# LSTM residual followed by a demodulated linear residual

A Trainium2 kernel in raw Bass, and a series of changes to it. Each change is traced through the code, then its result is given.

The kernel handles 8 sequences of 256 time steps in 16 blocks of 16 steps. The tensor engine projects `x` through `wx_sb` one block ahead into the gate banks `ifg_ps` and `o_ps`. Each step after the first adds the recurrent product there, with `Wh` and the hidden state split into fp16 high and low parts. ScalarE applies the tanh functions, VectorE updates cell and hidden state, and GpSimd (VectorE for the last block) adds the residual, modulates by `ys_rep` and finishes with `demod`, while DMAs load `x` and store `out`. Five engine blocks run their own instruction streams, and semaphores such as `gates_ready`, `c_ready`, `hi_made` and `l1_ready` order every hand-over; the preparation computes the weight scale, the first step's gates from `cond` and the demodulation factor.

## The reference

~~~python
import numpy as np
import jax
import jax.numpy as jnp
def _softmax(x, axis=-1):
    return jax.nn.softmax(x, axis=axis)
def _gelu(x):
    return jax.nn.gelu(x, approximate=True)
def _silu(x):
    return jax.nn.silu(x)
def _sigmoid(x):
    return jax.nn.sigmoid(x)
def _layernorm(x, axis=-1, eps=1e-05):
    m = jnp.mean(x, axis=axis, keepdims=True)
    v = jnp.var(x, axis=axis, keepdims=True)
    return (x - m) / jnp.sqrt(v + eps)
def _scatter_add(tgt, idx, src, axis=0):
    return tgt.at[idx].add(src)
def _segment_sum(src, seg, n):
    return jax.ops.segment_sum(src, seg, n)
kernel_name = 'mk_cond_resid_d2_seqx_r4_9b525d'
def setup_inputs(seed: int=0):
    np.random.seed(seed)
    _w = jnp.asarray
    def _rec_inputs():
        import jax
        import jax.numpy as jnp
        _rk = jax.random.key(seed)
        x = -0.000125 + 0.9999 * jax.random.normal(jax.random.fold_in(_rk, 1), (8, 256, 256), jnp.float32)
        _lenS = 256 - jax.random.randint(jax.random.fold_in(_rk, 7), (8,), 0, max(1, 256 // 4) + 1, jnp.int32)
        _lenS2 = 256 - jax.random.randint(jax.random.fold_in(_rk, 8), (8,), 0, max(1, 256 // 4) + 1, jnp.int32)
        cond_1024 = -0.00493535 + 1.00056 * jax.random.normal(jax.random.fold_in(_rk, 11), (8, 256), jnp.float32)
        return (x, cond_1024)
    x, cond_1024 = _rec_inputs()
    def _L0_cond_setup():
        import jax, jax.numpy as jnp
        import numpy as np
        def _lstm(x, h0, Wx, Wh, b):
            H = h0.shape[1]
            xW = jnp.einsum('ntd,dk->ntk', x, Wx) + b
            c0 = jnp.zeros_like(h0)
            def step(carry, xw_t):
                prev_h, prev_c = carry
                a = xw_t + prev_h @ Wh
                i = jax.nn.sigmoid(a[:, :H])
                f = jax.nn.sigmoid(a[:, H:2 * H])
                o = jax.nn.sigmoid(a[:, 2 * H:3 * H])
                g = jnp.tanh(a[:, 3 * H:])
                next_c = f * prev_c + i * g
                next_h = o * jnp.tanh(next_c)
                return ((next_h, next_c), next_h)
            _, hs = jax.lax.scan(step, (h0, c0), jnp.swapaxes(xW, 0, 1))
            return jnp.swapaxes(hs, 0, 1)
        key = jax.random.key(seed)
        k_x, k_h0, k_wx, k_wh = jax.random.split(key, 4)
        N, T, D, H = (64, 128, 256, 256)
        x = jax.random.normal(k_x, (N, T, D), dtype=jnp.float32)
        h0 = jax.random.normal(k_h0, (N, H), dtype=jnp.float32)
        Wx = jax.random.normal(k_wx, (D, 4 * H), dtype=jnp.float32) / jnp.sqrt(jnp.float32(D))
        Wh = jax.random.normal(k_wh, (H, 4 * H), dtype=jnp.float32) / jnp.sqrt(jnp.float32(H))
        b = jnp.zeros((4 * H,), dtype=jnp.float32)
        return {'x': x, 'h0': h0, 'Wx': Wx, 'Wh': Wh, 'b': b}
    _L0_cond_all = _L0_cond_setup()
    _L0_cond_in = {k: v for k, v in _L0_cond_all.items() if k in ('Wx', 'Wh', 'b')}
    del _L0_cond_all
    def _L1_cond_setup():
        import jax, jax.numpy as jnp
        import numpy as np
        IN_FEATURES = 256
        OUT_FEATURES = 256
        BATCH = 32
        SEQ = 256
        EPS = 1e-08
        key = jax.random.key(seed)
        k1, k2, k3 = jax.random.split(key, 3)
        Efou = jax.random.normal(k1, (BATCH, SEQ, IN_FEATURES), dtype=jnp.float32)
        y = jax.random.normal(k2, (BATCH, IN_FEATURES), dtype=jnp.float32)
        weight = jax.random.normal(k3, (IN_FEATURES, OUT_FEATURES), dtype=jnp.float32)
        return {'Efou': Efou, 'y': y, 'weight': weight}
    _L1_cond_all = _L1_cond_setup()
    _L1_cond_in = {k: v for k, v in _L1_cond_all.items() if k in ('weight',)}
    del _L1_cond_all
    return {'x': x, 'cond_1024': cond_1024, 'L0_cond_Wx': _L0_cond_in['Wx'], 'L0_cond_Wh': _L0_cond_in['Wh'], 'L0_cond_b': _L0_cond_in['b'], 'L1_cond_weight': _L1_cond_in['weight']}
def reference(x, cond_1024, L0_cond_Wx, L0_cond_Wh, L0_cond_b, L1_cond_weight):
    import jax
    import jax.numpy as jnp
    def _L0_cond_ref(x, h0, Wx, Wh, b):
        import jax, jax.numpy as jnp
        import numpy as np
        def _lstm(x, h0, Wx, Wh, b):
            H = h0.shape[1]
            xW = jnp.einsum('ntd,dk->ntk', x, Wx) + b
            c0 = jnp.zeros_like(h0)
            def step(carry, xw_t):
                prev_h, prev_c = carry
                a = xw_t + prev_h @ Wh
                i = jax.nn.sigmoid(a[:, :H])
                f = jax.nn.sigmoid(a[:, H:2 * H])
                o = jax.nn.sigmoid(a[:, 2 * H:3 * H])
                g = jnp.tanh(a[:, 3 * H:])
                next_c = f * prev_c + i * g
                next_h = o * jnp.tanh(next_c)
                return ((next_h, next_c), next_h)
            _, hs = jax.lax.scan(step, (h0, c0), jnp.swapaxes(xW, 0, 1))
            return jnp.swapaxes(hs, 0, 1)
        return _lstm(x, h0, Wx, Wh, b)
    def _L1_cond_ref(Efou, y, weight):
        import jax, jax.numpy as jnp
        import numpy as np
        IN_FEATURES = 256
        OUT_FEATURES = 256
        BATCH = 32
        SEQ = 256
        EPS = 1e-08
        scale = 1.0 / np.sqrt(np.float32(weight.shape[0]))
        ys = y * scale
        d = jax.lax.rsqrt(jnp.einsum('bi,io->bo', ys * ys, weight * weight) + EPS)
        out = jnp.einsum('bsi,io->bso', Efou * ys[:, None, :], weight) * d[:, None, :]
        return out
    x = x + _L0_cond_ref(x, cond_1024, L0_cond_Wx, L0_cond_Wh, L0_cond_b)
    x = x + _L1_cond_ref(x, cond_1024, L1_cond_weight)
    return x
_drawn_inputs = setup_inputs
def setup_inputs(seed=0):
    import zlib
    import numpy as np
    out = dict(_drawn_inputs(seed))
    spreads = {'L0_cond_b': (0.0, 0.1)}
    factors = {}
    for name, (base, spread) in spreads.items():
        noise = np.random.default_rng([zlib.crc32(name.encode()), seed]).standard_normal(out[name].shape)
        drawn = base * np.exp(spread * noise) if base else spread * noise
        out[name] = jnp.asarray(drawn.astype(out[name].dtype))
    for name, factor in factors.items():
        out[name] = (out[name] * factor).astype(out[name].dtype)
    return out
~~~

## The kernel

This version passes the check below.

~~~python
import concourse.bass as bass
from concourse import mybir
from contextlib import ExitStack
F32 = mybir.dt.float32
F16 = mybir.dt.float16
BF16 = mybir.dt.bfloat16
I32 = mybir.dt.int32
ALU = mybir.AluOpType
ACT = mybir.ActivationFunctionType
AX = mybir.AxisListType
P = 128
BT = 16
GATES = 4
EPS = 1e-8
WIN = 4
L0 = 2
NEWTON = 4
WU = (7, 1)
def lstm_modulated_residual(
    nc: bass.Bass,
    x: bass.AP,
    cond: bass.AP,
    Wx: bass.AP,
    Wh: bass.AP,
    b: bass.AP,
    W1: bass.AP,
    out: bass.AP,
):
    N, T, D = x.shape
    HID = D
    KC = D // P
    NB = T // BT
    G4 = GATES * HID
    assert N * BT == P and D == 2 * P and NB % 2 == 0 and NB >= 6
    HALVES = range(KC)
    IFO = 3 * HID
    ctx = ExitStack()
    with ctx:
        def sb(name, shape, dt=F32):
            return ctx.enter_context(nc.sbuf_tensor(name, shape, dt))
        def pb(name, shape, dt=F32):
            return ctx.enter_context(nc.psum_tensor(name, shape, dt))
        def sem(name):
            return ctx.enter_context(nc.semaphore(name))
        wx_sb = sb("wx_sb", [P, KC, G4])
        wh_sb = sb("wh_sb", [P, KC, G4])
        wh_hi = sb("wh_hi", [P, KC, G4], F16)
        wh_lo = sb("wh_lo", [P, KC, G4], F16)
        w1_sb = sb("w1_sb", [P, KC, D])
        w1_sq = sb("w1_sq", [P, KC, D])
        QUAD = 32
        ROWS = GATES * KC
        bias_rows = sb("bias_rows", [3 * QUAD, P])
        bias_rest = sb("bias_rest", [3 * QUAD, P])
        bias_parts = sb("bias_parts", [3 * QUAD, P], BF16)
        bias_sel = sb("bias_sel", [3 * QUAD, ROWS, P], BF16)
        warm = sb("warm", [P, 512], BF16)
        ident = sb("ident", [P, P])
        row_max = sb("row_max", [P, KC])
        all_max = sb("all_max", [P, KC])
        top = sb("top", [P, 1])
        max_pow2 = sb("max_pow2", [P, 1])
        scale_w = sb("scale_w", [P, 1])
        scale_ifo = sb("scale_ifo", [P, 1])
        scale_g = sb("scale_g", [P, 1])
        unscale = sb("unscale", [P, 1])
        cond_sb = sb("cond_sb", [N, D])
        h0T = sb("h0T", [P, 2, KC, BT, N])
        first_gates = sb("first_gates", [P, KC, GATES, N])
        h0_gates = sb("h0_gates", [P, KC, GATES, N])
        ys = sb("ys", [P, KC, N])
        ys_sq = sb("ys_sq", [P, KC, N])
        ys_rep = sb("ys_rep", [P, KC, BT, N])
        ys_sq_rep = sb("ys_sq_rep", [P, KC, BT, N])
        sq_sum = sb("sq_sum", [P, D])
        half_sum = sb("half_sum", [P, D])
        demod = sb("demod", [P, D])
        demod_sq = sb("demod_sq", [P, D])
        x_in = sb("x_in", [P, 2, D])
        XT = sb("XT", [P, 2, KC, BT, N])
        H_all = sb("H_all", [P, 2, KC, BT, N])
        XR = sb("XR", [P, KC, P])
        R = sb("R", [P, KC, P])
        Z = sb("Z", [P, KC, P])
        y_sb = sb("y_sb", [P, D])
        r_sb = sb("r_sb", [P, D])
        yd_sb = sb("yd_sb", [P, D])
        o_sb = sb("o_sb", [P, 2, D])
        tg = [[sb(f"tg{q}{h}", [P, 4, N]) for h in HALVES] for q in range(2)]
        to = [sb(f"to{q}", [P, KC, N]) for q in range(2)]
        uv = [[sb(f"uv{q}{h}", [P, 2, N]) for h in HALVES] for q in range(2)]
        tc = [[sb(f"tc{q}{h}", [P, N]) for h in HALVES] for q in range(2)]
        H_hi = [sb(f"H_hi{h}", [P, WIN, WIN, N], F16) for h in HALVES]
        H_lo = [sb(f"H_lo{h}", [P, WIN, WIN, N], F16) for h in HALVES]
        ifg_ps = [[pb(f"ifg_ps{q}{h}", [P, 4, BT, N]) for h in HALVES] for q in range(2)]
        o_ps = [pb(f"o_ps{q}", [P, 2 * KC, BT, N]) for q in range(2)]
        turn_ps = pb("turn_ps", [P, 512])
        xT_ps = turn_ps[:, 0:KC * P]
        r_ps = turn_ps[:, KC * P:2 * KC * P]
        y_ps = pb("y_ps", [P, 512])
        condT_ps = y_ps[:, 0:KC * N].rearrange("p (k s) -> p k s", k=KC)
        h0_ps = ifg_ps[1]
        x_loaded = [sem(f"x_loaded{q}") for q in range(2)]
        wx_loaded = sem("wx_loaded")
        wh_loaded = [sem(f"wh_loaded{k}") for k in range(KC)]
        b_loaded = sem("b_loaded")
        w1_loaded = sem("w1_loaded")
        cond_loaded = sem("cond_loaded")
        out_stored = [sem(f"out_stored{q}") for q in range(2)]
        warm_set = sem("warm_set")
        bias_cleared = sem("bias_cleared")
        sel_zero = sem("sel_zero")
        sel_ready = sem("sel_ready")
        ident_zero = sem("ident_zero")
        ident_ready = sem("ident_ready")
        prep = sem("prep")
        max_ready = sem("max_ready")
        allmax_ready = sem("allmax_ready")
        unscale_ready = sem("unscale_ready")
        condT_ready = sem("condT_ready")
        ys_ready = sem("ys_ready")
        h0_cleared = sem("h0_cleared")
        h0_ready = sem("h0_ready")
        h0_summed = sem("h0_summed")
        h0_scaled = sem("h0_scaled")
        first_summed = sem("first_summed")
        wx_scaled = [sem(f"wx_scaled{k}") for k in range(KC)]
        bias_ready = sem("bias_ready")
        scale_ready = sem("scale_ready")
        hi_ready = sem("hi_ready")
        split_ready = sem("split_ready")
        c0_ready = sem("c0_ready")
        ysq_ready = sem("ysq_ready")
        norm_in = sem("norm_in")
        norm_sums = sem("norm_sums")
        sums_copied = sem("sums_copied")
        pool_prep = sem("pool_prep")
        gates_ready = [sem(f"gates_ready{h}") for h in HALVES]
        tg_ready = [sem(f"tg_ready{h}") for h in HALVES]
        o_summed = sem("o_summed")
        uv_ready = [sem(f"uv_ready{h}") for h in HALVES]
        c_ready = [sem(f"c_ready{h}") for h in HALVES]
        tc_ready = [sem(f"tc_ready{h}") for h in HALVES]
        hi_made = [sem(f"hi_made{h}") for h in HALVES]
        full_made = [sem(f"full_made{h}") for h in HALVES]
        lo_made = [sem(f"lo_made{h}") for h in HALVES]
        x_turned = sem("x_turned")
        XT_ready = sem("XT_ready")
        XR_ready = sem("XR_ready")
        R_ready = sem("R_ready")
        Z_ready = sem("Z_ready")
        l1_ready = sem("l1_ready")
        l1_copied = sem("l1_copied")
        yd_ready = sem("yd_ready")
        o_ready = sem("o_ready")
        x_rows = x.rearrange("s t d -> t s d")
        out_rows = out.rearrange("s t d -> t s d")
        w_view = "(k p) n -> p k n"
        XW_CHUNKS = GATES * 3
        block = ctx.enter_context(nc.Block())
        @block.sync
        def _(sp):
            def load_x(n, q):
                sp.dma_start(x_in[:, q, :], x_rows[bass.ds(n * BT, BT)]).then_inc(x_loaded[q], 16)
            def block_io(n, q, first=False, ahead=2):
                if ahead >= 2:
                    sp.wait_ge(x_turned, n + 1)
                    load_x(n + 2, q)
                if not first:
                    sp.wait_ge(o_ready, n)
                    sp.dma_start(out_rows[bass.ds((n - 1) * BT, BT)], o_sb[:, 1 - q, :]).then_inc(out_stored[1 - q], 16)
            for k in range(KC):
                sp.dma_start(wh_sb[:, k, :], Wh[k * P:(k + 1) * P, :]).then_inc(wh_loaded[k], 16)
            sp.wait_ge(bias_cleared, 1)
            for i in range(3):
                sp.dma_start(bias_rows[QUAD * i:QUAD * i + ROWS, :], b.rearrange("(r n) -> r n", n=P)).then_inc(b_loaded, 16)
            sp.dma_start(wx_sb[:], Wx.rearrange(w_view, p=P)).then_inc(wx_loaded, 16)
            load_x(1, 1)
            block_io(0, 0, first=True)
            block_io(1, 1)
            with sp.Fori(1, NB // 2 - 1) as j:
                block_io(2 * j, 0)
                block_io(2 * j + 1, 1)
            block_io(NB - 2, 0, ahead=1)
            block_io(NB - 1, 1, ahead=0)
            sp.wait_ge(o_ready, NB)
            sp.dma_start(out_rows[(NB - 1) * BT:], o_sb[:, 1, :]).then_inc(out_stored[1], 16)
            for q in range(2):
                sp.wait_ge(out_stored[q], 16 * NB // 2)
        @block.scalar
        def _(act):
            act.dma_start(cond_sb[:], cond).then_inc(cond_loaded, 16)
            act.dma_start(x_in[:, 0, :], x_rows[0:BT]).then_inc(x_loaded[0], 16)
            act.dma_start(w1_sb[:], W1.rearrange(w_view, p=P)).then_inc(w1_loaded, 16)
            def copy_xT(n, q, piece):
                w = KC * P // 4
                flat = XT[:, q].rearrange("p k t s -> p (k t s)")
                ins = nc.scalar.mul(flat[:, piece * w:(piece + 1) * w], xT_ps[:, piece * w:(piece + 1) * w], 2.0)
                if piece == 3:
                    ins.then_inc(XT_ready, 1)
            def copy_l1(piece):
                w = D // 4
                at = slice(piece % 4 * w, (piece % 4 + 1) * w)
                if piece < 4:
                    nc.scalar.copy(y_sb[:, at], y_ps[:, at])
                else:
                    ins = nc.scalar.mul(r_sb[:, at], r_ps[:, at], 0.5)
                    if piece == 7:
                        ins.then_inc(l1_copied, 1)
            def side(n, q, s, first=False, ahead=2):
                if first and s == 1:
                    act.wait_ge(norm_sums, 1)
                    nc.scalar.copy(sq_sum[:], y_ps[:, 0:D]).then_inc(sums_copied, 1)
                if not first and 7 <= s < 11:
                    if s == 7:
                        if not isinstance(n, int) or n > 1:
                            act.wait_ge(o_ready, n - 1)
                        act.wait_ge(l1_ready, n)
                    copy_l1(2 * (s - 7))
                    copy_l1(2 * (s - 7) + 1)
                if ahead >= 2 and 12 <= s < 14:
                    if s == 12:
                        act.wait_ge(XR_ready, n + 1)
                        act.wait_ge(x_turned, n + 3)
                    copy_xT(n + 2, q, 2 * (s - 12))
                    copy_xT(n + 2, q, 2 * (s - 12) + 1)
            def steps(n, q, **edge):
                for s in range(BT):
                    r = s % 2
                    very_first = edge.get("first") and s == 0
                    for h in HALVES:
                        act.wait_ge(gates_ready[h], n * BT + s + 1)
                        gates = first_gates[:, h, 0:3] if very_first else ifg_ps[q][h][:, 0:3, s, :]
                        nc.scalar.activation(tg[r][h][:, 0:3, :], gates, ACT.Tanh,
                                             scale=unscale_reg).then_inc(tg_ready[h], 1)
                    act.wait_ge(o_summed, n * BT + s + 1)
                    gates = first_gates[:, :, 3] if very_first else o_ps[q][:, 0:KC, s, :]
                    nc.scalar.activation(to[r][:], gates, ACT.Tanh,
                                         scale=unscale_reg)
                    for h in HALVES:
                        act.wait_ge(c_ready[h], n * BT + s + 1)
                        nc.scalar.activation(tc[r][h][:], tg[1 - r][h][:, 3, :], ACT.Tanh,
                                             scale=0.5).then_inc(tc_ready[h], 1)
                    side(n, q, s, **edge)
            def first_x(n):
                act.wait_ge(x_turned, n + 1)
                for piece in range(4):
                    copy_xT(n, n, piece)
            first_x(0)
            act.wait_ge(wx_loaded, 16)
            act.wait_ge(scale_ready, 1)
            nc.scalar.mul(wx_sb[:, 0, 0:IFO], wx_sb[:, 0, 0:IFO], scale_ifo[:]).then_inc(wx_scaled[0], 1)
            nc.scalar.mul(wx_sb[:, 0, IFO:G4], wx_sb[:, 0, IFO:G4], scale_g[:]).then_inc(wx_scaled[0], 1)
            first_x(1)
            unscale_reg = ctx.enter_context(act.register("unscale_reg"))
            nc.scalar.reg_load(unscale_reg, unscale[0:1, 0:1].bitcast(I32))
            steps(0, 0, first=True)
            steps(1, 1)
            with act.Fori(1, NB // 2 - 1) as j:
                steps(2 * j, 0)
                steps(2 * j + 1, 1)
            steps(NB - 2, 0, ahead=1)
            steps(NB - 1, 1, ahead=0)
        @block.vector
        def _(dve):
            count = [0]
            def done(ins):
                count[0] += 1
                ins.then_inc(prep, 1)
                dve.wait_ge(prep, count[0])
            nc.vector.memset(warm[:], 0.0).then_inc(warm_set, 1)
            nc.vector.memset(bias_rows[:], 0.0).then_inc(bias_cleared, 1)
            nc.vector.memset(h0T[:].rearrange("p v k t s -> p (v k t s)"), 0.0).then_inc(h0_cleared, 1)
            for h in HALVES:
                nc.vector.memset(tg[0][h][:, 3, :], 0.0).then_inc(c0_ready, 1)
                for part in (H_hi, H_lo):
                    nc.vector.memset(part[h][:].rearrange("p w t s -> p (w t s)").bitcast(I32), 0).then_inc(c0_ready, 1)
            dve.wait_ge(condT_ready, 1)
            nc.vector.tensor_scalar(ys[:], condT_ps, float(D) ** -0.5, None, ALU.mult).then_inc(ys_ready, 1)
            dve.wait_ge(h0_cleared, 1)
            for v, factor in enumerate((0.5, 1.0)):
                nc.vector.tensor_scalar(h0T[:, v, :, 0, :], condT_ps, factor, None, ALU.mult).then_inc(h0_ready, 1)
            for k in range(KC):
                dve.wait_ge(wh_loaded[k], 16)
                nc.vector.tensor_reduce(row_max[:, k:k + 1], wh_sb[:, k, :], AX.X, ALU.max,
                                        apply_absolute_value=True).then_inc(max_ready, 1)
            dve.wait_ge(allmax_ready, 1)
            done(nc.vector.tensor_reduce(top[:], all_max[:], AX.X, ALU.max))
            done(nc.vector.tensor_scalar(max_pow2[:].bitcast(I32), top[:].bitcast(I32), 0x7F800000, None, ALU.bitwise_and))
            done(nc.vector.tensor_scalar(unscale[:], max_pow2[:], 2.0 ** -30, 2.0 ** -14, ALU.max, ALU.mult))
            done(nc.vector.reciprocal(scale_w[:], unscale[:]))
            nc.vector.tensor_scalar(scale_ifo[:], scale_w[:], 0.25, None, ALU.mult)
            nc.vector.tensor_scalar(scale_g[:], scale_w[:], 0.5, None, ALU.mult).then_inc(scale_ready, 1)
            dve.wait_ge(scale_ready, 1)
            for cols, scale in ((slice(0, IFO), scale_ifo), (slice(IFO, G4), scale_g)):
                ins = nc.vector.tensor_scalar(wh_hi[:, :, cols], wh_sb[:, :, cols], scale[:], None, ALU.mult)
                ins.then_inc(hi_ready, 1)
            dve.wait_ge(wx_loaded, 16)
            nc.vector.tensor_scalar(wx_sb[:, 1, 0:IFO], wx_sb[:, 1, 0:IFO], scale_ifo[:], None, ALU.mult).then_inc(wx_scaled[1], 1)
            nc.vector.tensor_scalar(wx_sb[:, 1, IFO:G4], wx_sb[:, 1, IFO:G4], scale_g[:], None, ALU.mult).then_inc(wx_scaled[1], 1)
            dve.wait_ge(h0_summed, 1)
            for h in HALVES:
                nc.vector.tensor_scalar(h0_gates[:, h], h0_ps[h][:, :, 0, :], scale_w[:], None, ALU.mult).then_inc(h0_scaled, 1)
            dve.wait_ge(hi_ready, 2)
            for cols, scale in ((slice(0, IFO), scale_ifo), (slice(IFO, G4), scale_g)):
                nc.vector.scalar_tensor_tensor(out=wh_lo[:, :, cols], in0=wh_sb[:, :, cols], scalar=scale[:],
                                               in1=wh_hi[:, :, cols], op0=ALU.mult,
                                               op1=ALU.subtract).then_inc(split_ready, 1)
            dve.wait_ge(h0_scaled, 2)
            for h in HALVES:
                dve.wait_ge(first_summed, h + 1)
                nc.vector.tensor_tensor(first_gates[:, h, 0:3], h0_gates[:, h, 0:3], ifg_ps[0][h][:, 0:3, 0, :],
                                        ALU.add).then_inc(gates_ready[h], 1)
            dve.wait_ge(first_summed, 3)
            nc.vector.tensor_tensor(first_gates[:, :, 3], h0_gates[:, :, 3], o_ps[0][:, 0:KC, 0, :],
                                    ALU.add).then_inc(o_summed, 1)
            def cell(n, h, s):
                r = s % 2
                dve.wait_ge(tg_ready[h], n * BT + s + 1)
                nc.vector.scalar_tensor_tensor(out=uv[r][h][:], in0=tg[r][h][:, 0:2, :], scalar=1.0,
                                               in1=tg[r][h][:, 2:4, :], op0=ALU.add,
                                               op1=ALU.mult).then_inc(uv_ready[h], 1)
                dve.wait_ge(uv_ready[h], n * BT + s + 1)
                nc.vector.scalar_tensor_tensor(out=tg[1 - r][h][:, 3, :], in0=uv[r][h][:, 1, :], scalar=0.5,
                                               in1=uv[r][h][:, 0, :], op0=ALU.mult,
                                               op1=ALU.add).then_inc(c_ready[h], 1)
            def hidden_hi(n, h, s):
                r = s % 2
                dve.wait_ge(tc_ready[h], n * BT + s + 1)
                w = (s + 1) % WIN
                nc.vector.scalar_tensor_tensor(out=H_hi[h][:, w, w, :], in0=to[r][:, h, :], scalar=1.0, in1=tc[r][h][:],
                                               op0=ALU.add, op1=ALU.mult).then_inc(hi_made[h], 1)
            def hidden(n, q, h, s):
                r = s % 2
                nc.vector.scalar_tensor_tensor(out=H_all[:, q, h, s, :], in0=to[r][:, h, :], scalar=1.0, in1=tc[r][h][:],
                                               op0=ALU.add, op1=ALU.mult).then_inc(full_made[h], 1)
            def hidden_lo(n, q, h, s):
                w = (s + 1) % WIN
                dve.wait_ge(full_made[h], n * BT + s + 1)
                nc.vector.tensor_tensor(H_lo[h][:, w, w, :], H_all[:, q, h, s, :], H_hi[h][:, w, w, :],
                                        ALU.subtract).then_inc(lo_made[h], 1)
            def steps(n, q, first=False):
                for s in range(BT):
                    for h in HALVES:
                        cell(n, h, s)
                    if s == 0 and not first and not (isinstance(n, int) and n < 2):
                        dve.wait_ge(R_ready, n - 1)
                    hidden_hi(n, 0, s)
                    hidden(n, q, 0, s)
                    hidden_hi(n, 1, s)
                    hidden(n, q, 1, s)
                    hidden_lo(n, q, 0, s)
                    hidden_lo(n, q, 1, s)
            dve.wait_ge(c0_ready, 3 * KC)
            steps(0, 0, first=True)
            steps(1, 1)
            with dve.Fori(1, NB // 2 - 1) as j:
                steps(2 * j, 0)
                steps(2 * j + 1, 1)
            steps(NB - 2, 0)
            steps(NB - 1, 1)
            dve.wait_ge(XR_ready, NB)
            dve.wait_ge(l1_ready, NB - 1)
            for h in HALVES:
                dve.wait_ge(full_made[h], NB * BT)
            flat = "p k t s -> p (k t s)"
            Rf = R[:].rearrange("p k m -> p (k m)")
            nc.vector.tensor_tensor(Rf, H_all[:, 1].rearrange(flat), XR[:].rearrange("p k m -> p (k m)"),
                                    ALU.add).then_inc(R_ready, 1)
            dve.wait_ge(R_ready, NB)
            nc.vector.tensor_tensor(Z[:].rearrange("p k m -> p (k m)"), Rf, ys_rep[:].rearrange(flat),
                                    ALU.mult).then_inc(Z_ready, 1)
            dve.wait_ge(o_ready, NB - 1)
            dve.wait_ge(out_stored[1], 8 * (NB - 2))
            dve.wait_ge(l1_ready, NB)
            nc.vector.tensor_tensor(yd_sb[:], y_ps[:, 0:D], demod[:], ALU.mult).then_inc(yd_ready, 1)
            dve.wait_ge(yd_ready, NB)
            nc.vector.scalar_tensor_tensor(out=o_sb[:, 1, :], in0=r_ps, scalar=0.5, in1=yd_sb[:], op0=ALU.mult,
                                           op1=ALU.add).then_inc(o_ready, 1)
        @block.gpsimd
        def _(pool):
            nc.gpsimd.memset(ident[:], 0.0).then_inc(ident_zero, 1)
            pool.wait_ge(ident_zero, 1)
            nc.gpsimd.affine_select(out=ident[:], in_=ident[:], compare_op=ALU.not_equal, fill=1.0, base=0,
                                    pattern=[[-1, P]], channel_multiplier=1).then_inc(ident_ready, 1)
            nc.gpsimd.memset(bias_sel[:], 0.0).then_inc(sel_zero, 1)
            pool.wait_ge(sel_zero, 1)
            for g, (rows, factor) in enumerate((((0, 3 * KC), 0.5), ((3 * KC, ROWS), 1.0))):
                for i in range(3):
                    if i > 0:
                        pool.wait_ge(sel_ready, 3 * g + i)
                    part = bias_sel[:, rows[0]:rows[1], :]
                    nc.gpsimd.affine_select(out=part, in_=part, compare_op=ALU.not_equal, fill=factor,
                                            base=-QUAD * i - rows[0], pattern=[[-1, rows[1] - rows[0]], [0, P]],
                                            channel_multiplier=1).then_inc(sel_ready, 1)
            pool.wait_ge(max_ready, KC)
            nc.gpsimd.partition_all_reduce(all_max[:], row_max[:], P, bass.bass_isa.ReduceOp.max).then_inc(allmax_ready, 1)
            count = [0]
            def done(ins):
                count[0] += 1
                ins.then_inc(pool_prep, 1)
                pool.wait_ge(pool_prep, count[0])
            pool.wait_ge(b_loaded, 48)
            done(nc.gpsimd.tensor_copy(bias_parts[:], bias_rows[:]))
            done(nc.gpsimd.tensor_tensor(bias_rest[:], bias_rows[:], bias_parts[:], ALU.subtract))
            second, third = slice(QUAD, 2 * QUAD), slice(2 * QUAD, 3 * QUAD)
            nc.gpsimd.tensor_copy(bias_parts[second, :], bias_rest[second, :])
            done(nc.gpsimd.tensor_copy(bias_parts[third, :], bias_rest[third, :]))
            done(nc.gpsimd.tensor_tensor(bias_rest[third, :], bias_rest[third, :], bias_parts[third, :], ALU.subtract))
            done(nc.gpsimd.tensor_copy(bias_parts[third, :], bias_rest[third, :]))
            pool.wait_ge(scale_ready, 1)
            nc.gpsimd.tensor_scalar(bias_parts[:], bias_parts[:], scale_w[0:3 * QUAD, :], None, ALU.mult).then_inc(bias_ready, 1)
            pool.wait_ge(ys_ready, 1)
            done(nc.gpsimd.tensor_tensor(ys_sq[:], ys[:], ys[:], ALU.mult))
            for k in range(KC):
                nc.gpsimd.tensor_copy(ys_sq_rep[:, k], ys_sq[:, k:k + 1, :].to_broadcast([P, BT, N])).then_inc(norm_in, 1)
            pool.wait_ge(w1_loaded, 16)
            nc.gpsimd.tensor_tensor(w1_sq[:], w1_sb[:], w1_sb[:], ALU.mult).then_inc(norm_in, 1)
            for k in range(KC):
                nc.gpsimd.tensor_scalar(ys_rep[:, k], ys[:, k:k + 1, :].to_broadcast([P, BT, N]), 0.5, None,
                                        ALU.mult).then_inc(ysq_ready, 1)
            def modulate(n, q):
                pool.wait_ge(XT_ready, n + 2)
                for h in HALVES:
                    pool.wait_ge(full_made[h], (n + 1) * BT)
                if not isinstance(n, int) or n > 0:
                    pool.wait_ge(l1_ready, n)
                flat = "p k t s -> p (k t s)"
                Rf = R[:].rearrange("p k m -> p (k m)")
                pool.wait_ge(XR_ready, n + 1)
                nc.gpsimd.tensor_tensor(Rf, H_all[:, q].rearrange(flat), XR[:].rearrange("p k m -> p (k m)"),
                                        ALU.add).then_inc(R_ready, 1)
                pool.wait_ge(R_ready, n + 1)
                nc.gpsimd.tensor_tensor(Z[:].rearrange("p k m -> p (k m)"), Rf, ys_rep[:].rearrange(flat),
                                        ALU.mult).then_inc(Z_ready, 1)
                keep_x(1 - q)
            def keep_x(q):
                nc.gpsimd.tensor_copy(XR[:].rearrange("p k m -> p (k m)"),
                                      XT[:, q].rearrange("p k t s -> p (k t s)")).then_inc(XR_ready, 1)
            def finish(n, q):
                pool.wait_ge(l1_copied, n + 1)
                nc.gpsimd.tensor_tensor(yd_sb[:], y_sb[:], demod[:], ALU.mult).then_inc(yd_ready, 1)
                pool.wait_ge(yd_ready, n + 1)
                if not isinstance(n, int) or n > 1:
                    pool.wait_ge(out_stored[q], 8 * (n - q))
                nc.gpsimd.tensor_tensor(o_sb[:, q, :], yd_sb[:], r_sb[:], ALU.add).then_inc(o_ready, 1)
            pool.wait_ge(XT_ready, 1)
            keep_x(0)
            pool.wait_ge(ysq_ready, 2)
            pool.wait_ge(sums_copied, 1)
            done(nc.gpsimd.tensor_scalar(sq_sum[:], sq_sum[:], EPS, None, ALU.add))
            nc.gpsimd.tensor_scalar(half_sum[:], sq_sum[:], 0.5, None, ALU.mult)
            done(nc.gpsimd.tensor_scalar(demod[:].bitcast(I32), sq_sum[:].bitcast(I32), -0.5, float(0x5F3759DF), ALU.mult, ALU.add))
            for _ in range(NEWTON):
                done(nc.gpsimd.tensor_tensor(demod_sq[:], demod[:], demod[:], ALU.mult))
                done(nc.gpsimd.tensor_tensor(demod_sq[:], demod_sq[:], half_sum[:], ALU.mult))
                done(nc.gpsimd.tensor_scalar(demod_sq[:], demod_sq[:], -1.0, 1.5, ALU.mult, ALU.add))
                done(nc.gpsimd.tensor_tensor(demod[:], demod[:], demod_sq[:], ALU.mult))
            for n in range(2):
                modulate(n, n)
                finish(n, n)
            with pool.Fori(1, NB // 2 - 1) as j:
                for q in range(2):
                    modulate(2 * j + q, q)
                    finish(2 * j + q, q)
            modulate(NB - 2, 0)
            finish(NB - 2, 0)
        @block.tensor
        def _(pe):
            def turn_x(n, q):
                pe.wait_ge(x_loaded[q], 8 * (n - q) + 16)
                for k in range(KC):
                    ins = nc.tensor.transpose(xT_ps[:, k * P:(k + 1) * P], x_in[:, q, k * P:(k + 1) * P], ident[:])
                ins.then_inc(x_turned, 1)
            def gate_at(q, h, gate):
                col = (0, 1, 3, 2)[gate] * HID + h * P
                to = ifg_ps[q][h][:, gate] if gate < 3 else o_ps[q][:, h]
                return to, slice(col, col + P)
            def opens_bank(h, gate):
                return gate == 0 or (gate == 3 and h == 0)
            def gates_from_x(q, piece):
                h, rest = divmod(piece, GATES * KC)
                gate, k = divmod(rest, KC)
                to, cols = gate_at(q, h, gate)
                return nc.tensor.matmul(to.rearrange("p t s -> p (t s)"), wx_sb[:, k, cols],
                                 XT[:, q, k].rearrange("p t s -> p (t s)"),
                                 start=k == 0 and opens_bank(h, gate), stop=True,
                                 skip_group_check=True)
            def gates_from_bias(q, piece):
                h, gate = divmod(piece, GATES)
                to, _ = gate_at(q, h, gate)
                row = (0, 1, 3, 2)[gate] * KC + h
                return nc.tensor.matmul(to.rearrange("p t s -> p (t s)"), bias_parts[:], bias_sel[:, row, :],
                                 start=False, stop=True, skip_group_check=True)
            def l1_product(k, half):
                cols = slice(half * P, (half + 1) * P)
                nc.tensor.matmul(y_ps[:, cols], Z[:, k], w1_sb[:, k, cols], start=(k == 0), stop=(k == KC - 1))
            def l1_turn():
                for k in range(KC):
                    ins = nc.tensor.transpose(r_ps[:, k * P:(k + 1) * P], R[:, k], ident[:])
                ins.then_inc(l1_ready, 1)
            XP = KC * GATES * KC
            def side(n, q, s, first=False, ahead=2):
                if ahead >= 1:
                    if s == 0:
                        pe.wait_ge(XT_ready, n + 2)
                    gates_from_x(1 - q, s)
                    if s >= BT // 2:
                        gates_from_bias(1 - q, s - BT // 2)
                if ahead >= 2 and s == 11:
                    if not first:
                        pe.wait_ge(l1_copied, n)
                    turn_x(n + 2, q)
                if not first:
                    if s == L0:
                        pe.wait_ge(Z_ready, n)
                    if L0 <= s < L0 + 4:
                        l1_product((s - L0) % 2, (s - L0) // 2)
                    if s == L0 + 4:
                        l1_turn()
            def recurrence(n, q, s):
                t = n * BT + s
                window = slice(s - s % WIN, s - s % WIN + WIN)
                def products(k, h, part, w, gates=range(3)):
                    for gate in gates:
                        to, cols = gate_at(q, h, gate)
                        ins = nc.tensor.matmul(to[:, window, :], w[:, k, cols], part[k][:, s % WIN],
                                               start=False, stop=True, skip_group_check=True)
                    return ins
                def hi_products(k, h):
                    products(k, h, H_hi, wh_hi)
                    products(k, h, H_hi, wh_lo)
                pe.wait_ge(hi_made[0], t)
                hi_products(0, 0)
                pe.wait_ge(tg_ready[1], t)
                hi_products(0, 1)
                pe.wait_ge(hi_made[1], t)
                hi_products(1, 0)
                pe.wait_ge(lo_made[0], t)
                products(0, 0, H_lo, wh_hi)
                pe.wait_ge(lo_made[1], t)
                products(1, 0, H_lo, wh_hi).then_inc(gates_ready[0], 1)
                products(0, 1, H_lo, wh_hi)
                hi_products(1, 1)
                products(1, 1, H_lo, wh_hi).then_inc(gates_ready[1], 1)
                for k in range(KC):
                    for part, w in ((H_hi, wh_hi), (H_hi, wh_lo), (H_lo, wh_hi)):
                        for h in HALVES:
                            ins = products(k, h, part, w, [3])
                ins.then_inc(o_summed, 1)
            def steps(n, q, **edge):
                for s in range(BT):
                    if s == 1 and edge.get("first"):
                        pe.wait_ge(split_ready, 2)
                    if s > 0 or not edge.get("first"):
                        recurrence(n, q, s)
                    side(n, q, s, **edge)
            def from_h0(h, gate, k):
                _, cols = gate_at(0, h, gate)
                return nc.tensor.matmul(h0_ps[h][:, gate].rearrange("p t s -> p (t s)"), wh_sb[:, k, cols],
                                        h0T[:, gate == 2, k].rearrange("p t s -> p (t s)"),
                                        start=(k == 0 and gate == 0), stop=True, skip_group_check=True)
            def warm_up(times):
                for _ in range(times):
                    nc.tensor.matmul(o_ps[1].rearrange("p a t s -> p (a t s)")[:], warm[:, 0:P], warm[:], start=True, stop=True)
            pe.wait_ge(warm_set, 1)
            warm_up(WU[0])
            pe.wait_ge(ident_ready, 1)
            pe.wait_ge(cond_loaded, 16)
            for k in range(KC):
                ins = nc.tensor.transpose(y_ps[:, k * N:(k + 1) * N], cond_sb[:, k * P:(k + 1) * P], ident[0:N, 0:N])
            ins.then_inc(condT_ready, 1)
            warm_up(WU[1])
            pe.wait_ge(h0_ready, 2)
            for k in range(KC):
                pe.wait_ge(wh_loaded[k], 16)
                for h in HALVES:
                    for gate in range(GATES):
                        ins = from_h0(h, gate, k)
                    if k == KC - 1 and h == KC - 1:
                        ins.then_inc(h0_summed, 1)
                if k == 0:
                    turn_x(0, 0)
            pe.wait_ge(XT_ready, 1)
            turn_x(1, 1)
            for gate in range(GATES):
                pe.wait_ge(wx_scaled[0], 2 if gate == 2 else 1)
                for h in HALVES:
                    gates_from_x(0, (GATES * h + gate) * KC)
            pe.wait_ge(wx_scaled[1], 2)
            pe.wait_ge(sel_ready, 6)
            pe.wait_ge(bias_ready, 1)
            for gates in ([(0, 0), (0, 1), (0, 2)], [(1, 0), (1, 1), (1, 2)], [(0, 3), (1, 3)]):
                for h, gate in gates:
                    gates_from_x(0, (GATES * h + gate) * KC + 1)
                for h, gate in gates:
                    ins = gates_from_bias(0, GATES * h + gate)
                ins.then_inc(first_summed, 1)
            pe.wait_ge(norm_in, 3)
            for k in range(KC):
                ins = nc.tensor.matmul(y_ps[:, 0:D], ys_sq_rep[:, k].rearrange("p t s -> p (t s)"), w1_sq[:, k],
                                       start=(k == 0), stop=(k == KC - 1))
            ins.then_inc(norm_sums, 1)
            pe.wait_ge(h0_scaled, 2)
            steps(0, 0, first=True)
            steps(1, 1)
            with pe.Fori(1, NB // 2 - 1) as j:
                steps(2 * j, 0)
                steps(2 * j + 1, 1)
            steps(NB - 2, 0, ahead=1)
            steps(NB - 1, 1, ahead=0)
            pe.wait_ge(Z_ready, NB)
            pe.wait_ge(l1_copied, NB - 1)
            for half in range(2):
                for k in range(KC):
                    l1_product(k, half)
            l1_turn()
_INS = ['x', 'cond_1024', 'L0_cond_Wx', 'L0_cond_Wh', 'L0_cond_b', 'L1_cond_weight']
_OUTS = [((8, 256, 256), 'float32')]
def kernel(**inputs):
    import numpy as _np
    import concourse.bacc as _bacc
    from concourse import mybir as _mybir
    from concourse.bass_utils import run_bass_kernel_spmd as _run
    nc = _bacc.Bacc("TRN2", target_bir_lowering=False, num_devices=1)
    arrays, args = {}, []
    for name in _INS:
        a = _np.ascontiguousarray(inputs[name])
        arrays[f"in_{name}_dram"] = a
        args.append(nc.dram_tensor(f"in_{name}_dram", a.shape, _mybir.dt.from_np(a.dtype), kind="ExternalInput").ap())
    for i, (shape, dtype) in enumerate(_OUTS):
        dt = _mybir.dt.from_np(_np.dtype(dtype))
        args.append(nc.dram_tensor(f"out_{i}_dram", shape, dt, kind="ExternalOutput").ap())
    lstm_modulated_residual(nc, *args)
    r = _run(nc, [arrays], core_ids=[0])
    got = tuple(r.results[0][f"out_{i}_dram"] for i in range(len(_OUTS)))
    return got[0]
~~~

## The check

Each version is built for the chip and then run in the instruction-level simulator with its race detector on. The run must end, and the outputs must be finite and agree with the reference within bounds. A version can fail by a data race (a PSUM bank conflict among them), a semaphore race, a deadlock, NaN or inf, wrong values, a read of memory that it has not written, or a refusal by the build. The simulator fills memory that was never written with NaN and refuses most reads of bytes that still belong to an earlier tile.

## Change 1, to the kernel above

~~~diff
--- before.py
+++ after.py
@@ -15,7 +15,7 @@
 WIN = 4
 L0 = 2
 NEWTON = 4
-WU = (7, 1)
+WU = (7, 2, 1, 1)
 def lstm_modulated_residual(
     nc: bass.Bass,
     x: bass.AP,
@@ -65,7 +65,7 @@
         scale_g = sb("scale_g", [P, 1])
         unscale = sb("unscale", [P, 1])
         cond_sb = sb("cond_sb", [N, D])
-        h0T = sb("h0T", [P, 2, KC, BT, N])
+        h0T = sb("h0T", [P, 2, KC, N])
         first_gates = sb("first_gates", [P, KC, GATES, N])
         h0_gates = sb("h0_gates", [P, KC, GATES, N])
         ys = sb("ys", [P, KC, N])
@@ -99,7 +99,7 @@
         r_ps = turn_ps[:, KC * P:2 * KC * P]
         y_ps = pb("y_ps", [P, 512])
         condT_ps = y_ps[:, 0:KC * N].rearrange("p (k s) -> p k s", k=KC)
-        h0_ps = ifg_ps[1]
+        h0_ps = y_ps[:, D:D + KC * GATES * N].rearrange("p (h g s) -> p h g s", h=KC, g=GATES)
         x_loaded = [sem(f"x_loaded{q}") for q in range(2)]
         wx_loaded = sem("wx_loaded")
         wh_loaded = [sem(f"wh_loaded{k}") for k in range(KC)]
@@ -119,7 +119,6 @@
         unscale_ready = sem("unscale_ready")
         condT_ready = sem("condT_ready")
         ys_ready = sem("ys_ready")
-        h0_cleared = sem("h0_cleared")
         h0_ready = sem("h0_ready")
         h0_summed = sem("h0_summed")
         h0_scaled = sem("h0_scaled")
@@ -270,16 +269,14 @@
                 dve.wait_ge(prep, count[0])
             nc.vector.memset(warm[:], 0.0).then_inc(warm_set, 1)
             nc.vector.memset(bias_rows[:], 0.0).then_inc(bias_cleared, 1)
-            nc.vector.memset(h0T[:].rearrange("p v k t s -> p (v k t s)"), 0.0).then_inc(h0_cleared, 1)
             for h in HALVES:
                 nc.vector.memset(tg[0][h][:, 3, :], 0.0).then_inc(c0_ready, 1)
                 for part in (H_hi, H_lo):
                     nc.vector.memset(part[h][:].rearrange("p w t s -> p (w t s)").bitcast(I32), 0).then_inc(c0_ready, 1)
             dve.wait_ge(condT_ready, 1)
             nc.vector.tensor_scalar(ys[:], condT_ps, float(D) ** -0.5, None, ALU.mult).then_inc(ys_ready, 1)
-            dve.wait_ge(h0_cleared, 1)
             for v, factor in enumerate((0.5, 1.0)):
-                nc.vector.tensor_scalar(h0T[:, v, :, 0, :], condT_ps, factor, None, ALU.mult).then_inc(h0_ready, 1)
+                nc.vector.tensor_scalar(h0T[:, v], condT_ps, factor, None, ALU.mult).then_inc(h0_ready, 1)
             for k in range(KC):
                 dve.wait_ge(wh_loaded[k], 16)
                 nc.vector.tensor_reduce(row_max[:, k:k + 1], wh_sb[:, k, :], AX.X, ALU.max,
@@ -292,21 +289,20 @@
             nc.vector.tensor_scalar(scale_ifo[:], scale_w[:], 0.25, None, ALU.mult)
             nc.vector.tensor_scalar(scale_g[:], scale_w[:], 0.5, None, ALU.mult).then_inc(scale_ready, 1)
             dve.wait_ge(scale_ready, 1)
+            dve.wait_ge(wx_loaded, 16)
+            nc.vector.tensor_scalar(wx_sb[:, 1, 0:IFO], wx_sb[:, 1, 0:IFO], scale_ifo[:], None, ALU.mult).then_inc(wx_scaled[1], 1)
+            nc.vector.tensor_scalar(wx_sb[:, 1, IFO:G4], wx_sb[:, 1, IFO:G4], scale_g[:], None, ALU.mult).then_inc(wx_scaled[1], 1)
             for cols, scale in ((slice(0, IFO), scale_ifo), (slice(IFO, G4), scale_g)):
                 ins = nc.vector.tensor_scalar(wh_hi[:, :, cols], wh_sb[:, :, cols], scale[:], None, ALU.mult)
                 ins.then_inc(hi_ready, 1)
-            dve.wait_ge(wx_loaded, 16)
-            nc.vector.tensor_scalar(wx_sb[:, 1, 0:IFO], wx_sb[:, 1, 0:IFO], scale_ifo[:], None, ALU.mult).then_inc(wx_scaled[1], 1)
-            nc.vector.tensor_scalar(wx_sb[:, 1, IFO:G4], wx_sb[:, 1, IFO:G4], scale_g[:], None, ALU.mult).then_inc(wx_scaled[1], 1)
             dve.wait_ge(h0_summed, 1)
-            for h in HALVES:
-                nc.vector.tensor_scalar(h0_gates[:, h], h0_ps[h][:, :, 0, :], scale_w[:], None, ALU.mult).then_inc(h0_scaled, 1)
+            nc.vector.tensor_scalar(h0_gates[:], h0_ps, scale_w[:], None, ALU.mult).then_inc(h0_scaled, 1)
+            dve.wait_ge(h0_scaled, 1)
             dve.wait_ge(hi_ready, 2)
             for cols, scale in ((slice(0, IFO), scale_ifo), (slice(IFO, G4), scale_g)):
                 nc.vector.scalar_tensor_tensor(out=wh_lo[:, :, cols], in0=wh_sb[:, :, cols], scalar=scale[:],
                                                in1=wh_hi[:, :, cols], op0=ALU.mult,
                                                op1=ALU.subtract).then_inc(split_ready, 1)
-            dve.wait_ge(h0_scaled, 2)
             for h in HALVES:
                 dve.wait_ge(first_summed, h + 1)
                 nc.vector.tensor_tensor(first_gates[:, h, 0:3], h0_gates[:, h, 0:3], ifg_ps[0][h][:, 0:3, 0, :],
@@ -557,9 +553,8 @@
                     side(n, q, s, **edge)
             def from_h0(h, gate, k):
                 _, cols = gate_at(0, h, gate)
-                return nc.tensor.matmul(h0_ps[h][:, gate].rearrange("p t s -> p (t s)"), wh_sb[:, k, cols],
-                                        h0T[:, gate == 2, k].rearrange("p t s -> p (t s)"),
-                                        start=(k == 0 and gate == 0), stop=True, skip_group_check=True)
+                return nc.tensor.matmul(h0_ps[:, h, gate], wh_sb[:, k, cols], h0T[:, gate == 2, k],
+                                 start=(k == 0 and h == 0 and gate == 0), stop=True, skip_group_check=True)
             def warm_up(times):
                 for _ in range(times):
                     nc.tensor.matmul(o_ps[1].rearrange("p a t s -> p (a t s)")[:], warm[:, 0:P], warm[:], start=True, stop=True)
@@ -579,10 +574,12 @@
                         ins = from_h0(h, gate, k)
                     if k == KC - 1 and h == KC - 1:
                         ins.then_inc(h0_summed, 1)
+                    warm_up(WU[2])
                 if k == 0:
                     turn_x(0, 0)
             pe.wait_ge(XT_ready, 1)
             turn_x(1, 1)
+            warm_up(WU[3])
             for gate in range(GATES):
                 pe.wait_ge(wx_scaled[0], 2 if gate == 2 else 1)
                 for h in HALVES:
@@ -597,11 +594,11 @@
                     ins = gates_from_bias(0, GATES * h + gate)
                 ins.then_inc(first_summed, 1)
             pe.wait_ge(norm_in, 3)
+            pe.wait_ge(h0_scaled, 1)
             for k in range(KC):
                 ins = nc.tensor.matmul(y_ps[:, 0:D], ys_sq_rep[:, k].rearrange("p t s -> p (t s)"), w1_sq[:, k],
                                        start=(k == 0), stop=(k == KC - 1))
             ins.then_inc(norm_sums, 1)
-            pe.wait_ge(h0_scaled, 2)
             steps(0, 0, first=True)
             steps(1, 1)
             with pe.Fori(1, NB // 2 - 1) as j:
~~~

The change moves `h0_ps` from `ifg_ps[1]` into columns of `y_ps`, shrinks `h0T` to match, scales `h0_gates` in one instruction, reorders VectorE preparation and adds warm-up matmuls. Two things are to be checked: whether the single `start` in `from_h0` makes every column group of `h0_ps` overwrite at `k == 0` and accumulate afterwards, and whether `h0_scaled` orders the read of `h0_ps` before the norm matmuls into `y_ps`.

`h0_ps` is columns 256 to 319 of `y_ps`, a tensor of 512 fp32 columns, one 2 KiB bank. It holds eight groups of eight columns. In `from_h0` only k = 0, h = 0, gate 0 has `start`. The Trainium skill's page "PSUM — Partial Sum Buffer" says that such a matmul clears the written bits of the whole bank on the quadrants it writes, here all four. The other seven groups at k = 0 find clear bits and overwrite; at k = 1 all eight find set bits and add. Between the passes `turn_x(0, 0)` writes `turn_ps` and `warm_up` writes `o_ps[1]`, which are other banks.

The last of the sixteen matmuls raises `h0_summed`, and matmuls complete in program order. The `tensor_scalar` that reads `h0_ps` then raises `h0_scaled` from 0 to 1, and `pe.wait_ge(h0_scaled, 1)` stands before the norm matmuls. Before that, `h0_ready` at 2 covers all three `condT_ps` reads, since `ys` comes first on VectorE's strict FIFO queue. Each hand-over of this bank in the preparation is ordered.

Verdict: it passes the check.

Result: the version passed the check.

## Change 2, on top of change 1

~~~diff
--- before.py
+++ after.py
@@ -274,9 +274,9 @@
                 for part in (H_hi, H_lo):
                     nc.vector.memset(part[h][:].rearrange("p w t s -> p (w t s)").bitcast(I32), 0).then_inc(c0_ready, 1)
             dve.wait_ge(condT_ready, 1)
-            nc.vector.tensor_scalar(ys[:], condT_ps, float(D) ** -0.5, None, ALU.mult).then_inc(ys_ready, 1)
             for v, factor in enumerate((0.5, 1.0)):
                 nc.vector.tensor_scalar(h0T[:, v], condT_ps, factor, None, ALU.mult).then_inc(h0_ready, 1)
+            nc.vector.tensor_scalar(ys[:], condT_ps, float(D) ** -0.5, None, ALU.mult).then_inc(ys_ready, 1)
             for k in range(KC):
                 dve.wait_ge(wh_loaded[k], 16)
                 nc.vector.tensor_reduce(row_max[:, k:k + 1], wh_sb[:, k, :], AX.X, ALU.max,
@@ -295,9 +295,6 @@
             for cols, scale in ((slice(0, IFO), scale_ifo), (slice(IFO, G4), scale_g)):
                 ins = nc.vector.tensor_scalar(wh_hi[:, :, cols], wh_sb[:, :, cols], scale[:], None, ALU.mult)
                 ins.then_inc(hi_ready, 1)
-            dve.wait_ge(h0_summed, 1)
-            nc.vector.tensor_scalar(h0_gates[:], h0_ps, scale_w[:], None, ALU.mult).then_inc(h0_scaled, 1)
-            dve.wait_ge(h0_scaled, 1)
             dve.wait_ge(hi_ready, 2)
             for cols, scale in ((slice(0, IFO), scale_ifo), (slice(IFO, G4), scale_g)):
                 nc.vector.scalar_tensor_tensor(out=wh_lo[:, :, cols], in0=wh_sb[:, :, cols], scalar=scale[:],
~~~

The change writes `ys` after `h0T` instead of before it, and takes out of the vector block the wait on `h0_summed`, the scaling of `h0_ps` into `h0_gates`, and the wait on `h0_scaled`. Two things are to be checked: whether `h0_gates` holds the scaled sums when `first_gates` is formed, and whether `h0_scaled` reaches the count the tensor block awaits before the norm matmuls.

`first_gates` is still formed from `h0_gates`, while the removed `tensor_scalar` was the instruction that filled `h0_gates`, so it holds no sums. The same instruction carried `.then_inc(h0_scaled, 1)`; the count stays 0 against `pe.wait_ge(h0_scaled, 1)`. Both are faults, but both lie behind the `from_h0` matmuls. That wait stands after them on the PE queue, and `first_gates` waits for `first_summed`, which PE raises after them.

VectorE's three reads of `condT_ps` now run in the order `h0T[:, 0]`, `h0T[:, 1]`, `ys`. `h0_ready` reaches 2 with the second. `pe.wait_ge(h0_ready, 2)` then passes, and `wh_loaded[0]` counts only a DMA, so the first `from_h0` may write while `ys` is still reading.

`condT_ps` is columns 0 to 15 and `h0_ps` columns 256 to 319 of one bank. The Trainium skill's page "PSUM — Partial Sum Buffer" counts a PE write beside a VectorE read in one bank and quadrant as a collision, disjoint columns included. The write and the `ys` read are unordered, which is a data race.

Verdict: it fails with a data race.

Result: the version failed with a data race.

~~~text
PsumBankConflict: PSUM bank conflict (core 0): PE WRITE(y_ps) and the earlier DVE READ(y_ps) both use PSUM bank 7, partitions 0-31, and nothing orders them: the earlier instruction is DVE instruction #11 and engine PE is only synchronized with DVE instructions through #10. Two engines may not access one 2048-byte PSUM bank within the same 32-partition quadrant at the same time, reads included and whether or not their bytes overlap (here partitions 0-127 on DVE and 0-127 on PE): the bank is one single-ported RAM per partition and the hardware does not arbitrate. On trn2 the NEFF runs to completion and NRT reports TRAINIUM_NC_ERROR_TYPE_PSUM_COLLISION (NRT_EXEC_COMPLETED_WITH_ERR, code 1004), a colliding read can return corrupted data and a colliding Activation or DVE write is mostly dropped; measured for every pairing of a PE write, an Activation read or write and a DVE read or write in one block, clean across quadrants and across banks. Order the two with a semaphore wait, or put them on different banks. (neuron-cc's scheduler fences such pairs, in a pass concourse does not run; Tile serializes the accesses to each PSUM bank.)
[cut]
~~~

## Change 3, to the kernel above

~~~diff
--- before.py
+++ after.py
@@ -15,7 +15,7 @@
 WIN = 4
 L0 = 2
 NEWTON = 4
-WU = (7, 1)
+WU = (7, 0, 0, 0)
 def lstm_modulated_residual(
     nc: bass.Bass,
     x: bass.AP,
@@ -191,6 +191,9 @@
         def _(act):
             act.dma_start(cond_sb[:], cond).then_inc(cond_loaded, 16)
             act.dma_start(x_in[:, 0, :], x_rows[0:BT]).then_inc(x_loaded[0], 16)
+            act.wait_ge(bias_cleared, 1)
+            for i in range(3):
+                act.dma_start(bias_rows[QUAD * i:QUAD * i + ROWS, :], b.rearrange("(r n) -> r n", n=P)).then_inc(b_loaded, 16)
             act.dma_start(w1_sb[:], W1.rearrange(w_view, p=P)).then_inc(w1_loaded, 16)
             def copy_xT(n, q, piece):
                 w = KC * P // 4
@@ -208,9 +211,6 @@
                     if piece == 7:
                         ins.then_inc(l1_copied, 1)
             def side(n, q, s, first=False, ahead=2):
-                if first and s == 1:
-                    act.wait_ge(norm_sums, 1)
-                    nc.scalar.copy(sq_sum[:], y_ps[:, 0:D]).then_inc(sums_copied, 1)
                 if not first and 7 <= s < 11:
                     if s == 7:
                         if not isinstance(n, int) or n > 1:
@@ -227,15 +227,12 @@
             def steps(n, q, **edge):
                 for s in range(BT):
                     r = s % 2
-                    very_first = edge.get("first") and s == 0
                     for h in HALVES:
                         act.wait_ge(gates_ready[h], n * BT + s + 1)
-                        gates = first_gates[:, h, 0:3] if very_first else ifg_ps[q][h][:, 0:3, s, :]
-                        nc.scalar.activation(tg[r][h][:, 0:3, :], gates, ACT.Tanh,
+                        nc.scalar.activation(tg[r][h][:, 0:3, :], ifg_ps[q][h][:, 0:3, s, :], ACT.Tanh,
                                              scale=unscale_reg).then_inc(tg_ready[h], 1)
                     act.wait_ge(o_summed, n * BT + s + 1)
-                    gates = first_gates[:, :, 3] if very_first else o_ps[q][:, 0:KC, s, :]
-                    nc.scalar.activation(to[r][:], gates, ACT.Tanh,
+                    nc.scalar.activation(to[r][:], o_ps[q][:, 0:KC, s, :], ACT.Tanh,
                                          scale=unscale_reg)
                     for h in HALVES:
                         act.wait_ge(c_ready[h], n * BT + s + 1)
@@ -292,12 +289,12 @@
             nc.vector.tensor_scalar(scale_ifo[:], scale_w[:], 0.25, None, ALU.mult)
             nc.vector.tensor_scalar(scale_g[:], scale_w[:], 0.5, None, ALU.mult).then_inc(scale_ready, 1)
             dve.wait_ge(scale_ready, 1)
+            dve.wait_ge(wx_loaded, 16)
+            nc.vector.tensor_scalar(wx_sb[:, 1, 0:IFO], wx_sb[:, 1, 0:IFO], scale_ifo[:], None, ALU.mult).then_inc(wx_scaled[1], 1)
+            nc.vector.tensor_scalar(wx_sb[:, 1, IFO:G4], wx_sb[:, 1, IFO:G4], scale_g[:], None, ALU.mult).then_inc(wx_scaled[1], 1)
             for cols, scale in ((slice(0, IFO), scale_ifo), (slice(IFO, G4), scale_g)):
                 ins = nc.vector.tensor_scalar(wh_hi[:, :, cols], wh_sb[:, :, cols], scale[:], None, ALU.mult)
                 ins.then_inc(hi_ready, 1)
-            dve.wait_ge(wx_loaded, 16)
-            nc.vector.tensor_scalar(wx_sb[:, 1, 0:IFO], wx_sb[:, 1, 0:IFO], scale_ifo[:], None, ALU.mult).then_inc(wx_scaled[1], 1)
-            nc.vector.tensor_scalar(wx_sb[:, 1, IFO:G4], wx_sb[:, 1, IFO:G4], scale_g[:], None, ALU.mult).then_inc(wx_scaled[1], 1)
             dve.wait_ge(h0_summed, 1)
             for h in HALVES:
                 nc.vector.tensor_scalar(h0_gates[:, h], h0_ps[h][:, :, 0, :], scale_w[:], None, ALU.mult).then_inc(h0_scaled, 1)
@@ -579,10 +576,12 @@
                         ins = from_h0(h, gate, k)
                     if k == KC - 1 and h == KC - 1:
                         ins.then_inc(h0_summed, 1)
+                    warm_up(WU[2])
                 if k == 0:
                     turn_x(0, 0)
             pe.wait_ge(XT_ready, 1)
             turn_x(1, 1)
+            warm_up(WU[3])
             for gate in range(GATES):
                 pe.wait_ge(wx_scaled[0], 2 if gate == 2 else 1)
                 for h in HALVES:
~~~

The change issues bias loads from the scalar queue, drops the `sq_sum` copy from the scalar `side`, makes step 0 read PSUM gates directly, scales `wx_sb` earlier and alters warm-ups. Two things are to be checked: whether `sums_copied` still reaches the count `gpsimd` awaits before computing `demod`, and whether `b_loaded` at 48 means that every DMA writing `bias_rows` has landed.

`pool.wait_ge(sums_copied, 1)` stands before `demod` is computed. The removed scalar lines held the copy into `sq_sum` with `.then_inc(sums_copied, 1)`, so the count stays 0 and GpSimd would stop there. Step 0 also loses the `h0` term, as `first_gates` is no longer read. A hang shows only when no engine can move, and step 0 follows the gate sums; the initial loads come before both.

`bias_rows` now has two loaders. The sync block issues three DMAs after `sp.wait_ge(bias_cleared, 1)`, and the scalar block issues three after `act.wait_ge(bias_cleared, 1)`, into the same eight-row ranges at partitions 0, 32 and 64. One memset releases both. `b_loaded` receives 6 × 16 = 96, against a wait for 48.

SP and ACT feed separate rings, and only a waited completion orders transfers across them; neither block waits on `b_loaded`. For each `i`, two writes of the same bytes are unordered: a data race. The values are identical, so that overlap alone would leave the same bytes, but 48 can also arrive with the third range still zero.

Verdict: it fails with a data race.

Result: the version failed with a data race.

~~~text
RaceCondition: Single-core race (core 0)
WRITE(bias_rows) without proper synchronization with prior op WRITE(bias_rows) that updates b_loaded to 16, but this WRITE only waited on b_loaded >= 0. Both are SDMA packets (numbered per (queue, engine) ring, over the whole run, in the order their producers registered them): prior is packets on HWDGE queue of SP (qSPDynamicHW) engines 0,1,2,3,4,5,6,7 (#2 on engine 0); current is packets on HWDGE queue of Activation (qActDynamicHW) engines 0,1,2,3,4,5,6,7 (#2 on engine 0): different DMA queues, and nothing but a waited semaphore orders packets across queues. Remedy: wait the earlier DMA's sem [cut]
[cut]
~~~

## Change 4, on top of change 1

~~~diff
--- before.py
+++ after.py
@@ -67,7 +67,6 @@
         cond_sb = sb("cond_sb", [N, D])
         h0T = sb("h0T", [P, 2, KC, N])
         first_gates = sb("first_gates", [P, KC, GATES, N])
-        h0_gates = sb("h0_gates", [P, KC, GATES, N])
         ys = sb("ys", [P, KC, N])
         ys_sq = sb("ys_sq", [P, KC, N])
         ys_rep = sb("ys_rep", [P, KC, BT, N])
@@ -120,8 +119,6 @@
         condT_ready = sem("condT_ready")
         ys_ready = sem("ys_ready")
         h0_ready = sem("h0_ready")
-        h0_summed = sem("h0_summed")
-        h0_scaled = sem("h0_scaled")
         first_summed = sem("first_summed")
         wx_scaled = [sem(f"wx_scaled{k}") for k in range(KC)]
         bias_ready = sem("bias_ready")
@@ -274,9 +271,9 @@
                 for part in (H_hi, H_lo):
                     nc.vector.memset(part[h][:].rearrange("p w t s -> p (w t s)").bitcast(I32), 0).then_inc(c0_ready, 1)
             dve.wait_ge(condT_ready, 1)
-            nc.vector.tensor_scalar(ys[:], condT_ps, float(D) ** -0.5, None, ALU.mult).then_inc(ys_ready, 1)
             for v, factor in enumerate((0.5, 1.0)):
                 nc.vector.tensor_scalar(h0T[:, v], condT_ps, factor, None, ALU.mult).then_inc(h0_ready, 1)
+            nc.vector.tensor_scalar(ys[:], condT_ps, float(D) ** -0.5, None, ALU.mult).then_inc(ys_ready, 1)
             for k in range(KC):
                 dve.wait_ge(wh_loaded[k], 16)
                 nc.vector.tensor_reduce(row_max[:, k:k + 1], wh_sb[:, k, :], AX.X, ALU.max,
@@ -295,9 +292,6 @@
             for cols, scale in ((slice(0, IFO), scale_ifo), (slice(IFO, G4), scale_g)):
                 ins = nc.vector.tensor_scalar(wh_hi[:, :, cols], wh_sb[:, :, cols], scale[:], None, ALU.mult)
                 ins.then_inc(hi_ready, 1)
-            dve.wait_ge(h0_summed, 1)
-            nc.vector.tensor_scalar(h0_gates[:], h0_ps, scale_w[:], None, ALU.mult).then_inc(h0_scaled, 1)
-            dve.wait_ge(h0_scaled, 1)
             dve.wait_ge(hi_ready, 2)
             for cols, scale in ((slice(0, IFO), scale_ifo), (slice(IFO, G4), scale_g)):
                 nc.vector.scalar_tensor_tensor(out=wh_lo[:, :, cols], in0=wh_sb[:, :, cols], scalar=scale[:],
@@ -305,11 +299,12 @@
                                                op1=ALU.subtract).then_inc(split_ready, 1)
             for h in HALVES:
                 dve.wait_ge(first_summed, h + 1)
-                nc.vector.tensor_tensor(first_gates[:, h, 0:3], h0_gates[:, h, 0:3], ifg_ps[0][h][:, 0:3, 0, :],
-                                        ALU.add).then_inc(gates_ready[h], 1)
+                nc.vector.scalar_tensor_tensor(out=first_gates[:, h, 0:3], in0=h0_ps[:, h, 0:3], scalar=scale_w[:],
+                                               in1=ifg_ps[0][h][:, 0:3, 0, :], op0=ALU.mult,
+                                               op1=ALU.add).then_inc(gates_ready[h], 1)
             dve.wait_ge(first_summed, 3)
-            nc.vector.tensor_tensor(first_gates[:, :, 3], h0_gates[:, :, 3], o_ps[0][:, 0:KC, 0, :],
-                                    ALU.add).then_inc(o_summed, 1)
+            nc.vector.scalar_tensor_tensor(out=first_gates[:, :, 3], in0=h0_ps[:, :, 3], scalar=scale_w[:],
+                                           in1=o_ps[0][:, 0:KC, 0, :], op0=ALU.mult, op1=ALU.add).then_inc(o_summed, 1)
             def cell(n, h, s):
                 r = s % 2
                 dve.wait_ge(tg_ready[h], n * BT + s + 1)
@@ -553,7 +548,7 @@
                     side(n, q, s, **edge)
             def from_h0(h, gate, k):
                 _, cols = gate_at(0, h, gate)
-                return nc.tensor.matmul(h0_ps[:, h, gate], wh_sb[:, k, cols], h0T[:, gate == 2, k],
+                nc.tensor.matmul(h0_ps[:, h, gate], wh_sb[:, k, cols], h0T[:, gate == 2, k],
                                  start=(k == 0 and h == 0 and gate == 0), stop=True, skip_group_check=True)
             def warm_up(times):
                 for _ in range(times):
@@ -571,9 +566,7 @@
                 pe.wait_ge(wh_loaded[k], 16)
                 for h in HALVES:
                     for gate in range(GATES):
-                        ins = from_h0(h, gate, k)
-                    if k == KC - 1 and h == KC - 1:
-                        ins.then_inc(h0_summed, 1)
+                        from_h0(h, gate, k)
                     warm_up(WU[2])
                 if k == 0:
                     turn_x(0, 0)
@@ -594,7 +587,7 @@
                     ins = gates_from_bias(0, GATES * h + gate)
                 ins.then_inc(first_summed, 1)
             pe.wait_ge(norm_in, 3)
-            pe.wait_ge(h0_scaled, 1)
+            pe.wait_ge(o_summed, 1)
             for k in range(KC):
                 ins = nc.tensor.matmul(y_ps[:, 0:D], ys_sq_rep[:, k].rearrange("p t s -> p (t s)"), w1_sq[:, k],
                                        start=(k == 0), stop=(k == KC - 1))
~~~

The change removes `h0_gates`, `h0_summed` and `h0_scaled`, forms `first_gates` directly from `h0_ps` and the gate banks, writes `ys` after `h0T`, and makes the norm matmuls wait on `o_summed`. Two things are to be checked: whether each `scalar_tensor_tensor` writing `first_gates` takes a legal set of PSUM tensor inputs, and whether the `ys` read of `condT_ps` is kept apart from the `from_h0` matmuls into `y_ps`.

The new instruction for `first_gates[:, h, 0:3]` takes `in0=h0_ps[:, h, 0:3]` and `in1=ifg_ps[0][h][:, 0:3, 0, :]`; the one for gate 3 takes `h0_ps[:, :, 3]` and `o_ps[0][:, 0:KC, 0, :]`. `h0_ps` is a view of `y_ps`, and `y_ps`, `ifg_ps` and `o_ps` all come from `pb`, which calls `nc.psum_tensor`. `scale_w[:]` is a [P, 1] pointer scalar in SBUF.

The Trainium skill's page "PSUM — Partial Sum Buffer" allows a VectorE instruction one tensor input from PSUM, pointer scalars not counted; given two, trn2 reads the second as zeros. Each of these three instructions has two, so step 0 would lose its `x` and bias part. The memory of both operands is known when the instruction is made, and the build refuses it.

`ys` is now the third reader of `condT_ps`, after the increment that brings `h0_ready` to 2. PE may therefore write `h0_ps` in the same bank beside that read. This second fault is a bank race, which needs instructions to run; the build stops first.

Verdict: the build refuses it.

Result: the version was refused by the build.

~~~text
AssertionError: scalar_tensor_tensor: in0 and in1 cannot both be in PSUM; an instruction reads at most one non-scalar input from PSUM (copy one to SBUF first)
  line 624, in kernel: lstm_modulated_residual(nc, *args)
  line 260, in lstm_modulated_residual: @block.vector
  line 302, in _: nc.vector.scalar_tensor_tensor(out=first_gates[:, h, 0:3], in0=h0_ps[:, h, 0:3], scalar=scale_w[:],
~~~
